# A change to a kernel

A Trainium2 kernel in raw Bass. Each change is traced through the code before it is run; then its result is given, and at the end why.

## The inputs

The reference program's inputs, by name, type and shape:

~~~text
L0_attn_x: float32 [2, 1024, 128]
L0_attn_Wq: float32 [16, 8, 8]
L0_attn_Wk: float32 [16, 8, 8]
L0_attn_Wv: float32 [16, 8, 8]
L0_attn_W_O: float32 [128, 128]
L0_ffn_Wqkv: float32 [6, 128, 3072]
L0_ffn_q_scale: float32 [6, 64]
L0_ffn_k_scale: float32 [6, 64]
L0_ffn_Wo: float32 [6, 1024, 128]
L0_ffn_ln_g: float32 [6, 128]
L0_ffn_ln_b: float32 [6, 128]
L0_ffn_W1: float32 [6, 128, 682]
L0_ffn_b1: float32 [6, 682]
L0_ffn_W2: float32 [6, 341, 128]
L0_ffn_b2: float32 [6, 128]
~~~

## The kernel

This version passes the check below. Parts that the changes do not touch are left out, as marked.

~~~python
from contextlib import ExitStack
import numpy as np
import concourse.bass as bass
from concourse import mybir
F32 = mybir.dt.float32
BF16 = mybir.dt.bfloat16
I32 = mybir.dt.int32
ALU = mybir.AluOpType
ACT = mybir.ActivationFunctionType
AX_X = mybir.AxisListType.X
P = 128
BANK = 512
PAIR = 2 * BANK
EPS = 1e-5
NORM_FLOOR = 1e-12
MASKED = -1e30
RSQRT_MAGIC = float(0x5F3759DF)
A_HEADS = 16
A_DIM = 8
A_SLOT = 32
A_PER_GROUP = P // A_SLOT
A_GROUPS = A_HEADS // A_PER_GROUP
HEADS = 16
HEAD_DIM = 64
HALF = HEAD_DIM // 2
WINDOW = 32
SIM_SCALE = 8.0
INNER = HEADS * HEAD_DIM
# ... lines 29 to 31 left out
def rotary_constants(n):
# ... lines 33 to 37 left out
    base = (half + f(0.4 * HEAD_DIM)) / f(1.4 * HEAD_DIM)
    power = (t - f(n // 2)) / f(WINDOW // 2)
    scale = np.power(base[None, :], power[:, None]).astype(f)
    cos, sin = np.cos(freqs), np.sin(freqs)
    tab_c = np.zeros((n, 2, HEAD_DIM), f)
    tab_s = np.zeros((n, 2, HEAD_DIM), f)
    for m, s in enumerate((scale, f(1.0) / scale)):
        tab_c[:, m, :HALF] = tab_c[:, m, HALF:] = cos * s
        tab_s[:, m, :HALF] = -sin * s
        tab_s[:, m, HALF:] = sin * s
    return tab_c, tab_s
def mask_constants():
    i = np.arange(P)
    ident = np.eye(P, dtype=np.float32)
    rows = np.where(i[None, :] <= i[:, None], 0.0, MASKED).astype(np.float32)
    r = (i % WINDOW)[:, None]
    k = np.arange(2 * WINDOW)[None, :]
    win = np.where((k >= r) & (k <= r + WINDOW), 0.0, MASKED).astype(np.float32)
    win0 = win.copy()
    win0[:WINDOW, :WINDOW] = MASKED
    own = (np.arange(A_HEADS * A_DIM)[None, :] // A_DIM == i[:, None] // A_DIM).astype(np.float32)
    return np.concatenate([ident, rows, rows.T, win, win0, own], axis=1)
class Once:
    def __init__(self, engine):
        self.engine, self.passed = engine, {}
    def wait_ge(self, sem, value):
        if value > self.passed.get(sem.name, 0):
            self.passed[sem.name] = value
            self.engine.wait_ge(sem, value)
class Count:
    def __init__(self):
        self.n = 0
    def up(self, by=1):
        self.n += by
        return by
SEMAPHORES = """x_in x_in1 ident_in masks_in wa_in wout_in tabs_in w0_in w1_in qk_in v_in gain0_in gain1_in ones_out
# ... lines 74 to 80 stand in the diff
    x, consts = ins["x"], ins["consts"]
    batches, seq, dim = x.shape
    layers = ins["Wqkv"].shape[0]
    tiles = seq // P
    all_tiles = batches * tiles
# ... lines 86 to 88 left out
    assert dim == P and ins["Wqkv"].shape[2] == 3 * INNER
    halves = tiles // GROUP
    n_tiles = layers * all_tiles
    n_groups = n_tiles // GROUP
    with ExitStack() as ctx:
        def sb(name, shape, dt=F32):
            return ctx.enter_context(nc.sbuf_tensor(name, shape, dt))
        S = {name: ctx.enter_context(nc.semaphore(name)) for name in SEMAPHORES}
        banks = ctx.enter_context(nc.psum_tensor("banks", [P, 4, PAIR], F32))
        ARENA = 37 * PAIR + 8
        arena = sb("arena", [P, ARENA])
# ... lines 100 to 105 left out
        ident = sb("ident", [P, P])[:, :]
        MASKS = 3 * P + 4 * WINDOW
        cst_b = sb("cst_b", [P, MASKS], BF16)
        ident_b = cst_b[:, 0:P]
        mask_rows, mask_cols = cst_b[:, P:2 * P], cst_b[:, 2 * P:3 * P]
        win_b = sb("win_b", [P, 2, 8, 2 * WINDOW], BF16)
        base_c, base_s = sb("base_c", [P, tiles, 2, HEAD_DIM]), sb("base_s", [P, tiles, 2, HEAD_DIM])
        X = sb("X", [P, all_tiles, P])
        RS = 2 * HEADS
        rs_h, rs_t, rs_g = sb("rs_h", [P, RS], I32), sb("rs_t", [P, RS]), sb("rs_g", [P, RS])
        stats = sb("stats", [P, 6])
        mean_var = sb("mean_var", [P, all_tiles, 2])
        ln_v, ln_r = sb("ln_v", [P, all_tiles]), sb("ln_r", [P, all_tiles])
        w_qkv = sb("w_qkv", [P, 3 * INNER])
        w_o = [sb(f"w_o{s}", [P, CHUNKS, P]) for s in range(2)]
        w_1 = [sb(f"w_1{s}", [P, 2 * ff]) for s in range(2)]
        w_2 = [sb(f"w_2{s}", [P, nf, P]) for s in range(2)]
        vecs = [sb(f"vecs{s}", [P, 2 + 2 * nf]) for s in range(2)]
# ... lines 124 to 130 stand in the diff
        RING = 3 * A_PER_GROUP
        a_groups = batches * A_GROUPS
        MAX_UNITS, WEIGH_UNITS = [], []
        for t in range(tiles):
# ... lines 135 to 141 left out
        units = a_groups * UNITS
        LEAD = UNITS + 8
        MAXIMA_AT, TAIL = 2, 10
        QS = [carve("A", seq // 2).bitcast(BF16) for _ in range(RING)]
        KS = [carve("A", seq // 2).bitcast(BF16) for _ in range(RING)]
# ... lines 147 to 152 left out
        m_neg = [carve("A", tiles * A_PER_GROUP).rearrange("p (t j) -> p t j", j=A_PER_GROUP) for _ in range(2)]
        M_ROWS = A_PER_GROUP * PARTS * tiles
        m_parts = [carve("A", M_ROWS // 2).bitcast(BF16).rearrange("p (j s t) -> p j s t", j=A_PER_GROUP, s=PARTS) for _ in range(2)]
        m_rows = [carve("A", P // 2).bitcast(BF16) for _ in range(2)]
        m_rest = carve("A", tiles * A_PER_GROUP).rearrange("p (j t) -> p j t", j=A_PER_GROUP)
        ones_b = carve("A", seq // 2).bitcast(BF16)
        w_rows = [carve("A", A_DIM) for _ in range(3)]
        w_out_a = carve("A", P)
        VA = carve("A", tiles * A_HEADS * A_SLOT).rearrange("p (t h d) -> p t h d", h=A_HEADS, d=A_SLOT)
        pt_ring = [carve("A", A_PER_GROUP * seq).rearrange("p (j q) -> p j q", j=A_PER_GROUP) for _ in range(2)]
# ... lines 163 to 166 left out
        cat = carve("A", all_tiles * P).rearrange("p (t d) -> p t d", d=P)
        def stack(*shape):
            flat = carve("F", int(np.prod(shape)))
            names = " ".join("abc"[:len(shape)])
            return flat.rearrange(f"p ({names}) -> p {names}", **dict(zip("abc", shape))) if len(shape) > 1 else flat
        PT = [stack(CHUNKS, P) for _ in range(2)]
        xfT = [stack(seq + 1) for b in range(batches)]
# ... lines 174 to 182 stand in the diff
        xf_n, xf_T = stack(GROUP, P), stack(GROUP * P)
        gel, uT = xf_n.rearrange("p t d -> p (t d)"), stack(nf, GROUP * P)
        YA = qk_sq.rearrange("p m (t d) -> p (m t) d", d=P)
        vw_in = [ctx.enter_context(nc.semaphore(f"vw{i}")) for i in range(3)]
        stack_in = [ctx.enter_context(nc.semaphore(f"stack{i}")) for i in range(RING)]
        rows_in = [ctx.enter_context(nc.semaphore(f"rows{i}")) for i in range(RING)]
        def of_tile(n):
            return n // all_tiles, n // tiles % batches, n % tiles
# ... lines 191 to 200 left out
        def windows_loaded(tile_count, i):
            return sum(4 * WPT - 2 * (n % tiles == 0) for n in range(i, tile_count, 3))
        last_on, pair_of, before = {}, {}, {}
        turns = Count()
        def place(use, n_pairs, *readers):
# ... lines 206 to 212 stand in the diff
        place(("a_vproj", 0), 3, "a_va", 1)
        for s in range(-LEAD, units + TAIL):
            k = s + LEAD
            if k < units:
                place(("a_sc", k), 3, "a_max", k + 1)
            g, at = divmod(k - MAXIMA_AT, UNITS)
            if at == UNITS - 1 and 0 <= g < a_groups:
                place(("a_mT", g), 3, "a_mrows", g + 1)
                if g % A_GROUPS == A_GROUPS - 3 and g // A_GROUPS + 1 < batches:
                    b = g // A_GROUPS + 1
                    place(("a_xT", b), 3, "a_xnT", b + 1)
                    for m in range(2):
                        place(("a_proj", b, m), 3, "a_rest", 2 * b + m + 1)
            if 0 <= s < units:
                place(("a_wsc", s), 3, "a_exp", s + 1)
            g, at = s // UNITS - 1, s % UNITS
            if g >= 0:
                b = g // A_GROUPS
                if at == 2 and g % A_GROUPS == A_GROUPS - 1 and b + 1 < batches:
                    place(("a_vproj", b + 1), 3, "a_va", b + 2)
                if at == 4:
# ... lines 234 to 240 stand in the diff
            if s < n_tiles and s % GROUP == 0:
                place(("xsT", s // GROUP), 4, "xs_ready", 2 * (s // GROUP) + 2)
            if 0 <= s - 7 < n_tiles:
                place(("wo", s - 7), 4, "x_attn", s - 7 + 1)
            if 0 <= s - 5 < n_tiles:
                place(("pv", s - 5), 4, "o_norm", 2 * (s - 5) + 2)
            if 0 <= s - 3 < n_tiles:
                place(("sc", s - 3), 4, "sub", s - 3 + 1)
                place(("v", s - 3), 4, "v_ready", s - 3 + 1)
            if 0 <= s - 6 < n_tiles:
                place(("oT", s - 6), 4, "ot", s - 6 + 1)
            G, k = (s - 10) // GROUP, (s - 10) % GROUP
            if s >= 10 and G < n_groups:
                if k == 0:
                    if G > 0:
                        place(("f4", G - 1), 4, "x_add", G)
                    place(("f0", G), 4, "xf_ready", 2 * G + 2)
                if k == 1:
                    place(("f1", G), 4, "xf_norm", G + 1)
                if k == 2:
                    place(("f2", G), 4, "xft", G + 1)
                if k == 3:
                    for c in range(nf):
                        place(("f3", G, c), 4, "u", nf * G + c + 1)
            if s >= 10 and G == n_groups and k == 0:
                place(("f4", G - 1), 4, "x_add", G)
            if 0 <= s - 4 < n_tiles:
                place(("pT", s - 4), 4, "pt", s - 4 + 1)
            if 0 <= s - 2 < n_tiles:
                place(("tk", s - 2), 4, "kt_ready", s - 2 + 1)
# ... lines 271 to 282 stand in the diff
                w.wait_ge(S["ident_in"], 16)
                w.wait_ge(S["x_norm"], (b + 1) * tiles)
                for t in range(tiles):
                    last = e.transpose(ps[:, P * t:P * (t + 1)], X[:, b * tiles + t, :], ident)
# ... lines 287 to 334 left out
            def a_gather(g, kt):
# ... lines 336 to 339 left out
                if kt == 0 and g:
                    w.wait_ge(S["a_acc"], g)
# ... lines 342 to 350 left out
            def a_group_out(g):
                ps = pair("a_accT", g)
                w.wait_ge(S["a_acc"], g + 1)
# ... lines 354 to 387 left out
            def shift_in(G):
                l, b, half = of_group(G)
                ps = pair("xsT", G)
                if l:
                    w.wait_ge(S["x_ff"], G - batches * halves + 1)
                for k in range(GROUP):
                    last = e.transpose(ps[:, P * k:P * (k + 1)], X[:, b * tiles + half * GROUP + k, :], ident)
                last.then_inc(S["xsT"], 1)
            def project(n):
                l, b, t = of_tile(n)
                for m in range(2):
                    ps = pair("proj", n, m)
                    w.wait_ge(S["qk_in"], 16 * (l + 1))
                    w.wait_ge(S["xs_ready"], 2 * (n // GROUP) + 2)
                    for c in range(2):
                        at = m * INNER + BANK * c
                        last = e.matmul(ps[:, BANK * c:BANK * (c + 1)], xsT[b][:, P * t:P * (t + 1)], w_qkv[:, at:at + BANK],
                                        start=True, stop=True)
                    last.then_inc(S["proj"], 1)
            def turn(n):
                for m, name in ((1, "tk"), (0, "tq")):
# ... lines 409 to 415 stand in the diff
                ps = pair("sc", n)
                for half in range(2):
                    e.matmul(ps[:, BANK * half:BANK * (half + 1)], ident_b,
                             win_b[:, int(t == 0), :, :].rearrange("p c k -> p (c k)"), start=True, stop=True)
                w.wait_ge(S["kt_ready"], n + 1)
                w.wait_ge(S["qt_ready"], n + 1)
                w.wait_ge(S["kp"], n + 1)
                for c in range(CHUNKS):
                    for half in range(2):
                        for i in range(WPT):
                            r = slice(64 * half, 64 * half + 64)
                            col = BANK * half + 2 * WINDOW * c
                            last = e.matmul(ps[WINDOW * i:WINDOW * (i + 1), col:col + 2 * WINDOW],
                                            QT[r, c, WINDOW * i:WINDOW * (i + 1)],
                                            KT[n % 2][r, c, WINDOW * i:WINDOW * (i + 2)],
# ... lines 431 to 434 left out
                w_v = w_qkv[:, 2 * INNER:3 * INNER].rearrange("p (i hp d) -> p hp i d", hp=2, d=P)
                for hp in range(2):
                    last = e.matmul(ps[:, BANK * hp:BANK * (hp + 1)], xsT[b][:, P * t:P * (t + 1)], w_v[:, hp],
                                    start=True, stop=True)
                last.then_inc(S["v_proj"], 1)
            def weights_turn(n):
                ps = pair("pT", n)
                w.wait_ge(S["ex"], n + 1)
                for c in range(CHUNKS):
                    last = e.transpose(ps[:, P * c:P * (c + 1)],
                                       PB[n % 2][:, 2 * c:2 * c + 2, :].rearrange("p h k -> p (h k)"), ident)
                last.then_inc(S["pT"], 1)
            def gather(n):
# ... lines 448 to 450 left out
                w.wait_ge(vw_in[n % 3], 16 * windows_loaded(n + 1, n % 3))
# ... lines 452 to 539 left out
        def vector_program(e):
            w = Once(e)
            ln_step, ss_step, f_step = Count(), Count(), Count()
            def ln_rsqrt(n, sem, count):
                y, v, h, t = ln_r[:, 0:n], ln_v[:, 0:n], rs_h[:, 0:n], rs_t[:, 0:n]
                w.wait_ge(sem, count.n)
                e.tensor_scalar(h, v.bitcast(I32), 1, None, ALU.logical_shift_right).then_inc(sem, count.up())
                w.wait_ge(sem, count.n)
                e.tensor_scalar(y.bitcast(I32), h, -1.0, RSQRT_MAGIC, ALU.mult, ALU.add).then_inc(sem, count.up())
                for _ in range(3):
                    w.wait_ge(sem, count.n)
                    e.tensor_tensor(t, y, y, ALU.mult).then_inc(sem, count.up())
                    w.wait_ge(sem, count.n)
                    e.scalar_tensor_tensor(out=t, in0=t, scalar=-0.5, in1=v, op0=ALU.mult, op1=ALU.mult).then_inc(sem, count.up())
                    w.wait_ge(sem, count.n)
                    e.scalar_tensor_tensor(out=y, in0=t, scalar=1.5, in1=y, op0=ALU.add, op1=ALU.mult).then_inc(sem, count.up())
                w.wait_ge(sem, count.n)
            def norm_tiles(src, dst, n, sem, count, done):
                for i in range(n):
                    w.wait_ge(sem, count.n)
                    e.bn_stats(stats[:, :], src[:, i, :]).then_inc(sem, count.up())
                    w.wait_ge(sem, count.n)
                    e.bn_aggr(mean_var[:, i, :], stats[:, :]).then_inc(sem, count.up())
                w.wait_ge(sem, count.n)
                e.tensor_scalar(ln_v[:, 0:n], mean_var[:, 0:n, 1], EPS, None, ALU.add).then_inc(sem, count.up())
                ln_rsqrt(n, sem, count)
                for i in range(n):
                    last = e.tensor_scalar(dst[:, i, :], src[:, i, :], mean_var[:, i, 0:1], ln_r[:, i:i + 1], ALU.subtract, ALU.mult)
                    if done is None or i < n - 1:
                        last.then_inc(sem, count.up())
                if done is not None:
                    last.then_inc(done, 1)
            def a_split(b, m):
                w.wait_ge(S["a_hi"], 2 * b + m + 1)
                w.wait_ge(S["a_lo"], 2 * b + m)
                e.tensor_tensor(rest, banks[:, pair_of["a_proj", b, m], :], parts[:, 0, :], ALU.subtract).then_inc(S["a_rest"], 1)
                w.wait_ge(S["a_mid"], 2 * b + m + 1)
                e.tensor_tensor(parts[:, 2, :], rest, parts[:, 1, :], ALU.subtract).then_inc(S["a_lo"], 1)
            def a_maximum(k):
# ... lines 579 to 583 left out
                e.tensor_reduce(m_neg[g % 2][:, qt, j0:j0 + many],
                                banks[:, pair_of["a_sc", k], :].rearrange("p (j n) -> p j n", j=many)[:, :, 0:n],
                                AX_X, ALU.max, negate=True).then_inc(S["a_max"], 1)
# ... lines 587 to 599 left out
            def a_group_cat(g):
# ... lines 601 to 606 left out
                e.tensor_tensor(
                    cat[:, b * tiles:(b + 1) * tiles, :].rearrange("p t (g j d) -> p t g j d", j=A_PER_GROUP, d=A_DIM)[:, :, g % A_GROUPS],
                    psv[:, :, :, 0:A_DIM], a_sum.unsqueeze(3).to_broadcast([P, tiles, A_PER_GROUP, A_DIM]),
                    ALU.mult).then_inc(S["a_cat"], 1)
            def a_output(b):
# ... lines 612 to 615 left out
                e.tensor_tensor(ya.rearrange("p t d -> p (t d)"), banks[:, pair_of["a_out", b], :],
                                xa.rearrange("p t d -> p (t d)"), ALU.add).then_inc(S["a_y"], 1)
            for b in range(batches):
                w.wait_ge(S["x_in" if b == 0 else "x_in1"], 16)
                xb = X[:, b * tiles:(b + 1) * tiles, :]
                for i in range(tiles):
                    w.wait_ge(S["ln_step"], ln_step.n)
                    e.bn_stats(stats[:, :], xb[:, i, :]).then_inc(S["ln_step"], ln_step.up())
                    w.wait_ge(S["ln_step"], ln_step.n)
                    e.bn_aggr(mean_var[:, i, :], stats[:, :]).then_inc(S["ln_step"], ln_step.up())
                w.wait_ge(S["ln_step"], ln_step.n)
                e.tensor_scalar(ln_v[:, 0:tiles], mean_var[:, 0:tiles, 1], EPS, None, ALU.add).then_inc(S["ln_step"], ln_step.up())
                ln_rsqrt(tiles, S["ln_step"], ln_step)
                for i in range(tiles):
                    e.tensor_scalar(xb[:, i, :], xb[:, i, :], mean_var[:, i, 0:1], ln_r[:, i:i + 1], ALU.subtract,
                                    ALU.mult).then_inc(S["x_norm"], 1)
                w.wait_ge(S["x_norm"], (b + 1) * tiles)
                if b == 0:
# ... lines 634 to 636 left out
                    for m in range(2):
                        at = 3 * P + 2 * WINDOW * m
                        e.tensor_copy(win_b[:, m, :, :], cst_b[:, at:at + 2 * WINDOW].unsqueeze(1).to_broadcast([P, 8, 2 * WINDOW])
# ... lines 640 to 644 left out
            for s in range(-LEAD, units + TAIL):
# ... lines 646 to 651 left out
                if at == UNITS - 1 and 0 <= g < a_groups and g % A_GROUPS == A_GROUPS - 3 and g // A_GROUPS + 1 < batches:
# ... lines 653 to 657 left out
                        a_group_cat(g)
                    if at == 9 and g % A_GROUPS == A_GROUPS - 1:
                        a_output(g // A_GROUPS)
            w.wait_ge(S["ya_out"], 16 * batches)
# ... lines 662 to 681 stand in the diff
                w.wait_ge(S["wo"], n + 1)
                if l:
                    w.wait_ge(S["x_ff"], n // GROUP - batches * halves + 1)
                e.tensor_tensor(xt, banks[:, pair_of["wo", n], 0:P], xt, ALU.add).then_inc(S["x_attn"], 1)
            def sums(n):
                w.wait_ge(S["ex"], n + 1)
                w.wait_ge(S["o_norm"], max(0, 2 * (n - 1)))
                e.tensor_reduce(sm_t[:, :], PB[n % 2], AX_X, ALU.add).then_inc(S["sm"], 1)
                w.wait_ge(S["sm"], n + 1)
                e.reciprocal(rs_o[n % 2][:, :], sm_t[:, :]).then_inc(S["recip"], 1)
            def normalise(n):
                ps = banks[:, pair_of["pv", n], :].rearrange("p (hp f i d) -> p hp f i d", hp=2, f=2, d=HEAD_DIM)
                rs = rs_o[n % 2][:, :].rearrange("p (f i hp) -> p hp f i", f=2, hp=2)
                to = O[n % 2].rearrange("p (i hp f d) -> p hp f i d", hp=2, f=2, d=HEAD_DIM)
# ... lines 696 to 698 left out
                for hp in range(2):
                    e.tensor_tensor(to[:, hp], ps[:, hp], rs[:, hp].unsqueeze(3).to_broadcast([P, 2, CHUNKS // 2, HEAD_DIM]),
                                    ALU.mult).then_inc(S["o_norm"], 1)
            def subtract(n):
                sc = banks[:, pair_of["sc", n], :].rearrange("p (h k) -> p h k", k=2 * WINDOW)
                w.wait_ge(S["sc"], n + 1)
                w.wait_ge(S["sub"], n)
                e.tensor_reduce(mx_t[:, :], sc, AX_X, ALU.max).then_inc(S["mx"], 1)
                w.wait_ge(S["mx"], n + 1)
                w.wait_ge(S["pT"], max(0, n - 1))
                w.wait_ge(S["sm"], max(0, n - 1))
                e.tensor_tensor(PB[n % 2], sc, mx_t[:, :].unsqueeze(2).to_broadcast([P, HEADS, 2 * WINDOW]), ALU.subtract
# ... lines 711 to 730 stand in the diff
                src = banks[:, pair_of["f1", G], :].rearrange("p (t d) -> p t d", d=P)
                w.wait_ge(S["f_T"], G + 1)
                w.wait_ge(S["u"], nf * G)
                norm_tiles(src, xf_n, GROUP, S["f_step"], f_step, S["xf_norm"])
                w.wait_ge(S["xf_norm"], G + 1)
            def ff_gain(G):
# ... lines 737 to 740 left out
                e.tensor_scalar(xf_T, banks[:, pair_of["f2", G], 0:BANK], vecs[l % 2][:, 0:1], vecs[l % 2][:, 1:2],
                                ALU.mult, ALU.add).then_inc(S["xft"], 1)
            def ff_gate(G):
                l, b, half = of_group(G)
                for c, n in enumerate(ff_rows):
                    w.wait_ge(S["gel"], nf * G + c + 1)
                    w.wait_ge(S["f_out"], G)
                    e.scalar_tensor_tensor(out=uT[0:n, c, :], in0=banks[0:n, pair_of["f3", G, c], 0:BANK],
                                           scalar=vecs[l % 2][0:n, 2 + c:3 + c], in1=gel[0:n, :], op0=ALU.add,
                                           op1=ALU.mult).then_inc(S["u"], 1)
            def ff_residual(G):
# ... lines 752 to 755 left out
                e.tensor_tensor(xg, banks[:, pair_of["f4", G], 0:BANK].rearrange("p (t d) -> p t d", d=P), xg,
                                ALU.add).then_inc(S["x_add"], 1)
            def nothing(G):
                pass
            for s in range(steps):
# ... lines 761 to 767 stand in the diff
                    sums(s - 4)
                if 0 <= s - 5 < n_tiles:
                    normalise(s - 5)
                if 0 <= s - 3 < n_tiles:
                    subtract(s - 3)
                if s >= 10:
                    G, k = (s - 10) // GROUP, (s - 10) % GROUP
                    if k == 0 and G > 0:
# ... lines 776 to 783 stand in the diff
                w.wait_ge(S["x_ff"], n_groups - (all_tiles - t0) // GROUP + 1)
                e.tensor_tensor(YA[:, g, :], X[:, g, :], YA[:, g, :], ALU.add).then_inc(S["final"], 1)
        def scalar_program(e):
            w = Once(e)
            def a_copy_x(b):
# ... lines 789 to 792 left out
                e.copy(xnT, banks[:, pair_of["a_xT", b], :]).then_inc(S["a_xnT"], 1)
            def a_split(b, m):
# ... lines 795 to 798 left out
                e.copy(parts[:, 0, :], banks[:, pair_of["a_proj", b, m], :]).then_inc(S["a_hi"], 1)
                w.wait_ge(S["a_rest"], 2 * b + m + 1)
                e.copy(parts[:, 1, :], rest).then_inc(S["a_mid"], 1)
            def a_copy_v(b):
# ... lines 803 to 805 left out
                e.copy(VA[:, :, :, 0:A_DIM], banks[:, pair_of["a_vproj", b], :].rearrange("p (t h d) -> p t h d", t=tiles, d=A_DIM)
                       ).then_inc(S["a_va"], 1)
            def a_maxima_rows(g):
# ... lines 809 to 811 left out
                e.copy(m_rows[g % 2][0:M_ROWS, :], banks[0:M_ROWS, pair_of["a_mT", g], 0:P]).then_inc(S["a_mrows"], 1)
            def a_exp(s):
# ... lines 814 to 817 left out
                e.activation(pt_ring[quad % 2][:, j0:j0 + many, 0:n],
                             banks[:, pair_of["a_wsc", s], :].rearrange("p (j n) -> p j n", j=many)[:, :, 0:n], ACT.Exp,
                             scale=float(A_DIM) ** -0.5).then_inc(S["a_exp"], 1)
            def a_copy_sums(g):
                w.wait_ge(S["a_gather"], (g + 1) * tiles)
                w.wait_ge(S["a_accT"], g)
                e.copy(accT, banks[:, 3, :]).then_inc(S["a_acc"], 1)
# ... lines 825 to 828 left out
            for s in range(-LEAD, units + TAIL):
                g, at = divmod(s + LEAD - MAXIMA_AT, UNITS)
                if at == UNITS - 1 and 0 <= g < a_groups:
# ... lines 832 to 846 left out
            w.wait_ge(S["zero_xs"], batches)
            def shift_in(G):
                l, b, half = of_group(G)
                c0 = half * GROUP * P
                ps = banks[:, pair_of["xsT", G], :]
                w.wait_ge(S["xsT"], G + 1)
                w.wait_ge(S["v_proj"], max(0, GROUP * (G - 2)))
                w.wait_ge(S["proj"], max(0, 2 * GROUP * (G - 2)))
                e.copy(xsT[b][0:64, c0:c0 + GROUP * P], ps[0:64, 0:GROUP * P]).then_inc(S["xs_ready"], 1)
                e.copy(xsT[b][64:P, c0 + 1:c0 + 1 + GROUP * P], ps[64:P, 0:GROUP * P]).then_inc(S["xs_ready"], 1)
            def project(n):
                raw = qk_raw[n % 2]
                for m in range(2):
                    ps = banks[:, pair_of["proj", n, m], :]
# ... lines 861 to 867 stand in the diff
            def turn(n):
                w.wait_ge(S["tk"], n + 1)
                w.wait_ge(S["sc"], max(0, n - 1))
                w.wait_ge(S["kp"], n)
                e.copy(KT[n % 2][:, :, WINDOW:WINDOW + P], banks[:, pair_of["tk", n], :].rearrange("p (c q) -> p c q", q=P)
                       ).then_inc(S["kt_ready"], 1)
                w.wait_ge(S["tq"], n + 1)
                w.wait_ge(S["sc"], n)
# ... lines 876 to 885 stand in the diff
            def weights(n):
                w.wait_ge(S["pT"], n + 1)
                w.wait_ge(S["pv"], max(0, n - 1))
                e.copy(PT[n % 2].rearrange("p c q -> p (c q)"), banks[:, pair_of["pT", n], :]).then_inc(S["pt"], 1)
            def outputs(n):
                w.wait_ge(S["oT"], n + 1)
                w.wait_ge(S["wo"], n)
                e.copy(OT.rearrange("p c q -> p (c q)"), banks[:, pair_of["oT", n], :]).then_inc(S["ot"], 1)
            def ff_shift(G):
                l, b, half = of_group(G)
                c0 = half * GROUP * P
                ps = banks[:, pair_of["f0", G], :]
                w.wait_ge(S["f_xT"], G + 1)
                w.wait_ge(S["zero_xf"], batches)
                w.wait_ge(S["f_T"], max(0, G - (1 if half else 2)))
                e.copy(xfT[b][0:64, c0:c0 + GROUP * P], ps[0:64, 0:GROUP * P]).then_inc(S["xf_ready"], 1)
                e.copy(xfT[b][64:P, c0 + 1:c0 + 1 + GROUP * P], ps[64:P, 0:GROUP * P]).then_inc(S["xf_ready"], 1)
            def ff_gelu(G):
                l, b, half = of_group(G)
                w.wait_ge(S[f"w{l % 2}_in"], 16 * (4 + 3 * nf + 1) * (l // 2 + 1))
                for c, n in enumerate(ff_rows):
# ... lines 907 to 909 left out
                    e.activation(gel[0:n, :], banks[0:n, pair_of["f3", G, c], BANK:PAIR], ACT.Gelu,
# ... lines 911 to 930 left out
        def gpsimd_program(e):
            w = Once(e)
            newton = Count()
# ... lines 934 to 937 left out
            w.wait_ge(S["wa_in"], 48)
            w.wait_ge(S["masks_in"], 16)
            for m in range(3):
# ... lines 941 to 959 stand in the diff
                e.memset(xsT[b][HEAD_DIM:P, 0:1], 0.0).then_inc(S["zero_xs"], 1)
                w.wait_ge(S["zero_xs"], b + 1)
# ... lines 962 to 968 stand in the diff
                    w.wait_ge(S["newton"], newton.n)
                    e.tensor_tensor(t, t, v, ALU.mult).then_inc(S["newton"], newton.up())
                    w.wait_ge(S["newton"], newton.n)
                    e.tensor_scalar(t, t, -0.5, 1.5, ALU.mult, ALU.add).then_inc(S["newton"], newton.up())
                    w.wait_ge(S["newton"], newton.n)
                    last = e.tensor_tensor(y, y, t, ALU.mult)
                    if i < 2:
                        last.then_inc(S["newton"], newton.up())
                        w.wait_ge(S["newton"], newton.n)
                last.then_inc(S["rn"], 1)
                w.wait_ge(S["rn"], n + 1)
            def rotate(n):
# ... lines 981 to 994 stand in the diff
                if t == 0:
                    e.memset(KT[n % 2][:, :, 0:WINDOW], 0.0).then_inc(S["kp"], 1)
                else:
                    w.wait_ge(S["kt_ready"], n)
                    e.tensor_copy(KT[n % 2][:, :, 0:WINDOW], KT[(n - 1) % 2][:, :, P:P + WINDOW]).then_inc(S["kp"], 1)
            def first_values(n):
                w.wait_ge(S["pv"], max(0, n - 2))
                for hp in range(2):
                    e.memset(Vw[n % 3][64 * hp:64 * hp + WINDOW, 0, :], 0.0).then_inc(S["vw_first"], 1)
                w.wait_ge(S["vw_first"], 2 * (n // tiles + 1))
            def ff_bias(G):
                l, b, half = of_group(G)
                xg = X[:, b * tiles + half * GROUP:b * tiles + (half + 1) * GROUP, :]
                w.wait_ge(S["x_add"], G + 1)
# ... lines 1009 to 1016 stand in the diff
                    ff_bias((s - 14) // GROUP)
# ... lines 1018 to 1026 stand in the diff
                s = l % 2
                done = S[f"w{s}_in"]
                if l >= 2:
                    w.wait_ge(S["f_out"], (l - 1) * batches * halves)
                    w.wait_ge(S["x_ff"], (l - 1) * batches * halves)
                e.dma_start(w_o[s][:, :, :], ins["Wo"][l].rearrange("(c p) d -> p c d", p=P)).then_inc(done, 16)
                e.dma_start(w_1[s][:, :], ins["W1"][l]).then_inc(done, 16)
                for c, n in enumerate(ff_rows):
                    e.dma_start(w_2[s][0:n, c, :], ins["W2"][l, P * c:P * c + n, :]).then_inc(done, 16)
                    for m in range(2):
                        at = m * ff + P * c
                        e.dma_start(vecs[s][0:n, 2 + m * nf + c:3 + m * nf + c],
                                    ins["b1"][l, at:at + n].rearrange("(p a) -> p a", a=1)).then_inc(done, 16)
                e.dma_start(vecs[s][:, 0:1], ins["ln_g"][l].rearrange("(p a) -> p a", a=1)).then_inc(done, 16)
                e.dma_start(vecs[s][:, 1:2], ins["ln_b"][l].rearrange("(p a) -> p a", a=1)).then_inc(done, 16)
                e.dma_start(b2_all[s][:, :], ins["b2"][l:l + 1, :].to_broadcast([P, P])).then_inc(done, 16)
            def load_qk(l):
                w.wait_ge(S["proj"], 2 * all_tiles * l)
                e.dma_start(w_qkv[:, 0:2 * INNER], ins["Wqkv"][l, :, 0:2 * INNER]).then_inc(S["qk_in"], 16)
            def load_v(l):
                w.wait_ge(S["v_proj"], all_tiles * l)
                e.dma_start(w_qkv[:, 2 * INNER:3 * INNER], ins["Wqkv"][l, :, 2 * INNER:3 * INNER]).then_inc(S["v_in"], 16)
            def load_gains(l):
                w.wait_ge(S["tab_s"], 2 * l)
                w.wait_ge(S["tab_c"], l)
                for m, name in enumerate(("q_scale", "k_scale")):
                    e.dma_start(qk_gain[:, m, :], ins[name][l:l + 1, :].to_broadcast([P, HEAD_DIM])).then_inc(S[f"gain{m}_in"], 16)
            def load_stacks(g):
                b = g // A_GROUPS
                for j in range(A_PER_GROUP):
# ... lines 1057 to 1062 left out
                    for s in range(PARTS):
                        rows = slice(ROWS // PARTS * s, ROWS // PARTS * (s + 1))
                        e.dma_start(QS[slot][rows, :], q[:, s:s + 1, :].to_broadcast([A_DIM, PARTS, seq])).then_inc(stack_in[slot], 16)
# ... lines 1066 to 1090 left out
            e.dma_start(ident, consts[:, 0:P]).then_inc(S["ident_in"], 16)
# ... lines 1092 to 1101 left out
            for tab, src in ((base_c, ins["tab_c"]), (base_s, ins["tab_s"])):
                e.dma_start(tab[:, :, :, :], src.rearrange("(t p) m d -> p t m d", p=P)).then_inc(S["tabs_in"], 16)
# ... lines 1104 to 1107 left out
            load_gains(0)
            for s in range(-LEAD, units + TAIL):
                g, at = divmod(s + LEAD - MAXIMA_AT, UNITS)
                if at == UNITS - 1 and 0 <= g < a_groups:
# ... lines 1112 to 1116 left out
                if g >= 0:
                    if at == 0 and g + 3 < a_groups:
# ... lines 1119 to 1121 left out
            def windows(n):
                l, b, t = of_tile(n)
                w.wait_ge(S["pv"], max(0, n - 2))
                w.wait_ge(S["v_ready"], n + 1)
# ... lines 1126 to 1134 stand in the diff
                            r = 64 * hp + WINDOW * (1 - prior)
                            e.dma_start(Vw[n % 3][r:r + WINDOW, i, :], src[:, BANK * hp:BANK * (hp + 1)]).then_inc(vw_in[n % 3], 16)
            w.wait_ge(S["ya_out"], 16 * batches)
            for s in range(steps):
                if s and s < n_tiles and s % all_tiles == 0:
                    load_qk(s // all_tiles)
                if s >= all_tiles and s < n_tiles and s % all_tiles == 3:
                    load_v(s // all_tiles)
                if 0 <= s - 3 < n_tiles:
                    windows(s - 3)
                if s >= 14 and (s - 14) % GROUP == 0:
# ... lines 1146 to 1153 stand in the diff
                b, first = divmod(t0, tiles)
                w.wait_ge(S["final"], t0 // GROUP + 1)
                e.dma_start(out[b, P * first:P * (first + GROUP), :].rearrange("(t p) d -> p t d", p=P), YA[:, t0:t0 + GROUP, :]
                            ).then_inc(S["out_done"], 16)
            w.wait_ge(S["out_done"], 16 * all_tiles // GROUP)
# ... lines 1159 to 1168 left out
def kernel(**inputs):
# ... lines 1170 to 1175 left out
    arrays["tab_c"], arrays["tab_s"] = rotary_constants(shape[1])
    ins = {n: nc.dram_tensor(n, a.shape, mybir.dt.from_np(a.dtype), kind="ExternalInput").ap() for n, a in arrays.items()}
# ... lines 1178 to 1184 left out
~~~

## The check

Each version is built for the chip and then run in the instruction-level simulator with its race detector on. The run must end, and the outputs must be finite and agree with the reference within bounds. A version can fail by a data race, a semaphore race, a deadlock, NaN or inf, wrong values, a read of memory that it has not written, or a refusal by the build. The simulator fills memory that was never written with NaN and refuses most reads of bytes that still belong to an earlier tile.

## Change 1, to the kernel above

~~~diff
--- before.py
+++ after.py
@@ -74,7 +74,7 @@
 parts0_out parts1_out xa_in rows_out ya_out ya_back out_done
 ln_step x_norm masks_b wdiag ones_set a_xT a_xnT a_proj a_hi a_rest a_mid a_lo a_vproj a_va va_set
 a_sc a_max a_mstep a_mlo a_mT a_mrows a_wsc a_exp a_gather a_acc a_accT a_recip a_cat a_out a_y
-tab_c tab_s zero_xs zero_xf xsT xs_ready proj raw sq ss_sum ss_step seed newton rn qn sw rc rot tk tq kt_ready qt_ready kp
+tab_c tab_s zero_xs zero_xf xsT xs_ready proj raw sq ss_sum ss_step seed newton rn rc sw rs rot tk tq kt_ready qt_ready kp
 sc mx sub v_proj v_ready vw_first ex sm recip pT pt pv o_norm oT ot wo x_attn
 f_xT xf_ready f_T f_step xf_norm f_nT xft h gel u f_out x_add x_ff final""".split()
 def build(nc, ins, out, scratch, parts_dram, rows_dram):
@@ -124,7 +124,7 @@
         b2_all = [sb(f"b2_all{s}", [P, P]) for s in range(2)]
         qk_gain = sb("qk_gain", [P, 2, HEAD_DIM])
         tab_cl, tab_sl = sb("tab_cl", [P, tiles, 2, HEAD_DIM]), sb("tab_sl", [P, tiles, 2, HEAD_DIM])
-        ss, rn = sb("ss", [P, 2 * HEADS]), sb("rn", [P, 2 * HEADS])
+        ss, rn = [[sb(f"{name}{i}", [P, 2 * HEADS]) for i in range(2)] for name in ("ss", "rn")]
         mx_t, sm_t, rs_o = sb("mx_t", [P, HEADS]), sb("sm_t", [P, HEADS]), [sb(f"rs_o{i}", [P, HEADS]) for i in range(2)]
         PARTS = 3
         ROWS = A_DIM * PARTS * PARTS
@@ -174,9 +174,9 @@
         PB, QT = [stack(HEADS, 2 * WINDOW) for _ in range(2)], stack(CHUNKS, P)
         xsT = [stack(seq + 1) for b in range(batches)]
         qk_raw = [stack(2, INNER) for _ in range(2)]
-        qk_sq, qk_sw, qk_rot = stack(2, INNER), stack(2, INNER), stack(2, INNER)
+        qk_sq, qk_sw, qk_rot = stack(2, INNER), stack(2, INNER), [stack(2, INNER) for _ in range(2)]
         KT = [stack(CHUNKS, WINDOW + P) for _ in range(2)]
-        V = [stack(INNER) for _ in range(3)]
+        V = [stack(INNER) for _ in range(2)]
         Vw = [stack(WPT, INNER // 2) for _ in range(3)]
         O = [stack(INNER) for _ in range(2)]
         OT = stack(CHUNKS, P)
@@ -206,7 +206,7 @@
             i = turns.n % n_pairs
             turns.up()
             pair_of[use], before[use] = i, last_on.get(i)
-            last_on[i] = readers
+            last_on[i] = [readers[k:k + 2] for k in range(0, len(readers), 2)]
         place(("a_xT", 0), 3, "a_xnT", 1)
         for m in range(2):
             place(("a_proj", 0, m), 3, "a_rest", m + 1)
@@ -234,7 +234,7 @@
                     place(("a_accT", g), 3, "a_cat", g + 1)
                 if at == 8 and g % A_GROUPS == A_GROUPS - 1:
                     place(("a_out", b), 3, "a_y", b + 1)
-        last_on[3] = ("a_acc", a_groups)
+        last_on[3] = [("a_acc", a_groups)]
         turns.n = 0
         steps = n_tiles + 7 + 5
         for s in range(steps):
@@ -271,12 +271,12 @@
                 place(("tq", s - 2), 4, "qt_ready", s - 2 + 1)
             if s < n_tiles:
                 for m in range(2):
-                    place(("proj", s, m), 4, "sq", 2 * s + m + 1)
+                    place(("proj", s, m), 4, "sq", 2 * s + m + 1, "rc", 2 * s + m + 1)
         def tensor_program(e):
             w = Once(e)
             def pair(*use):
-                if before[use]:
-                    w.wait_ge(S[before[use][0]], before[use][1])
+                for done, count in before[use] or []:
+                    w.wait_ge(S[done], count)
                 return banks[:, pair_of[use], :]
             def a_project(b):
                 ps = pair("a_xT", b)
@@ -409,7 +409,7 @@
                     ps = pair(name, n)
                     w.wait_ge(S["rot"], 2 * n + 2 - m)
                     for c in range(CHUNKS):
-                        last = e.transpose(ps[:, P * c:P * (c + 1)], qk_rot[:, m, P * c:P * (c + 1)], ident)
+                        last = e.transpose(ps[:, P * c:P * (c + 1)], qk_rot[n % 2][:, m, P * c:P * (c + 1)], ident)
                     last.then_inc(S[name], 1)
             def score(n):
                 l, b, t = of_tile(n)
@@ -662,20 +662,23 @@
             w.wait_ge(S["a_y"], batches)
             def norms(n):
                 w.wait_ge(S["sq"], 2 * n + 2)
-                w.wait_ge(S["rn"], n)
-                w.wait_ge(S["rc"], 2 * n)
-                e.tensor_reduce(ss[:, :], qk_sq.rearrange("p m (h d) -> p (m h) d", d=HEAD_DIM), AX_X, ALU.add).then_inc(S["ss_sum"], 1)
+                w.wait_ge(S["rn"], max(0, n - 1))
+                w.wait_ge(S["rot"], max(0, 2 * (n - 1)))
+                v = ss[n % 2]
+                e.tensor_reduce(v[:, :], qk_sq.rearrange("p m (h d) -> p (m h) d", d=HEAD_DIM), AX_X, ALU.add).then_inc(S["ss_sum"], 1)
                 w.wait_ge(S["ss_sum"], n + 1)
-                e.tensor_scalar(ss[:, :], ss[:, :], NORM_FLOOR ** 2, None, ALU.max).then_inc(S["ss_step"], ss_step.up())
+                e.tensor_scalar(v[:, :], v[:, :], NORM_FLOOR ** 2, None, ALU.max).then_inc(S["ss_step"], ss_step.up())
                 w.wait_ge(S["ss_step"], ss_step.n)
-                e.tensor_scalar(rs_h[:, :], ss[:, :].bitcast(I32), 1, None, ALU.logical_shift_right).then_inc(S["ss_step"], ss_step.up())
+                e.tensor_scalar(rs_h[:, :], v[:, :].bitcast(I32), 1, None, ALU.logical_shift_right).then_inc(S["ss_step"], ss_step.up())
                 w.wait_ge(S["ss_step"], ss_step.n)
-                e.tensor_scalar(rn[:, :].bitcast(I32), rs_h[:, :], -1.0, RSQRT_MAGIC, ALU.mult, ALU.add).then_inc(S["seed"], 1)
-            def add(n):
+                e.tensor_scalar(rn[n % 2][:, :].bitcast(I32), rs_h[:, :], -1.0, RSQRT_MAGIC, ALU.mult, ALU.add).then_inc(S["seed"], 1)
+            def scale(n):
+                w.wait_ge(S["rn"], n + 1)
                 for m in (1, 0):
-                    w.wait_ge(S["sw"], 4 * n + 2 * m + 2)
-                    w.wait_ge(S["rc"], 2 * n + m + 1)
-                    e.tensor_tensor(qk_rot[:, m, :], qk_rot[:, m, :], qk_sw[:, m, :], ALU.add).then_inc(S["rot"], 1)
+                    w.wait_ge(S["rs"], 2 * n + 2 - m)
+                    to = qk_rot[n % 2][:, m, :].rearrange("p (h d) -> p h d", d=HEAD_DIM)
+                    e.tensor_tensor(to, to, rn[n % 2][:, HEADS * m:HEADS * (m + 1)].unsqueeze(2).to_broadcast([P, HEADS, HEAD_DIM]),
+                                    ALU.mult).then_inc(S["rot"], 1)
             def residual(n):
                 l, b, t = of_tile(n)
                 xt = X[:, b * tiles + t, :]
@@ -711,20 +714,13 @@
                                 ).then_inc(S["sub"], 1)
             def rotate(n):
                 l, b, t = of_tile(n)
-                raw = qk_raw[n % 2]
-                w.wait_ge(S["rn"], n + 1)
-                w.wait_ge(S["raw"], 2 * n + 2)
+                w.wait_ge(S["tab_c"], l + 1)
+                w.wait_ge(S["tk"], max(0, n - 1))
+                w.wait_ge(S["tq"], max(0, n - 1))
                 for m in range(2):
-                    e.tensor_tensor(raw[:, m, :].rearrange("p (h d) -> p h d", d=HEAD_DIM),
-                                    raw[:, m, :].rearrange("p (h d) -> p h d", d=HEAD_DIM),
-                                    rn[:, HEADS * m:HEADS * (m + 1)].unsqueeze(2).to_broadcast([P, HEADS, HEAD_DIM]),
-                                    ALU.mult).then_inc(S["qn"], 1)
-                for m in range(2):
-                    w.wait_ge(S["qn"], 2 * n + m + 1)
-                    w.wait_ge(S["tab_c"], l + 1)
-                    w.wait_ge(S["tq" if m == 0 else "tk"], n)
-                    e.tensor_tensor(qk_rot[:, m, :].rearrange("p (h d) -> p h d", d=HEAD_DIM),
-                                    raw[:, m, :].rearrange("p (h d) -> p h d", d=HEAD_DIM),
+                    w.wait_ge(S["proj"], 2 * n + m + 1)
+                    e.tensor_tensor(qk_rot[n % 2][:, m, :].rearrange("p (h d) -> p h d", d=HEAD_DIM),
+                                    banks[:, pair_of["proj", n, m], :].rearrange("p (h d) -> p h d", d=HEAD_DIM),
                                     tab_cl[:, t, m, :].unsqueeze(1).to_broadcast([P, HEADS, HEAD_DIM]),
                                     ALU.mult).then_inc(S["rc"], 1)
             def ff_norm(G):
@@ -761,7 +757,7 @@
                 if 0 <= s - 1 < n_tiles:
                     norms(s - 1)
                 if 0 <= s - 2 < n_tiles:
-                    add(s - 2)
+                    scale(s - 2)
                 if 0 <= s - 7 < n_tiles:
                     residual(s - 7)
                 if 0 <= s - 4 < n_tiles:
@@ -776,8 +772,8 @@
                         ff_residual(G - 1)
                     if G < n_groups:
                         (nothing, ff_norm, ff_gain, ff_gate)[k](G)
-                if 0 <= s - 1 < n_tiles:
-                    rotate(s - 1)
+                if s < n_tiles:
+                    rotate(s)
             w.wait_ge(S["ya_back"], 16)
             for t0 in range(0, all_tiles, GROUP):
                 g = slice(t0, t0 + GROUP)
@@ -861,7 +857,6 @@
                     w.wait_ge(S["proj"], 2 * n + m + 1)
                     if n >= 2:
                         w.wait_ge(S["sw"], 4 * (n - 1))
-                        w.wait_ge(S["rc"], 2 * (n - 1))
                     e.copy(raw[:, m, :], ps).then_inc(S["raw"], 1)
                     w.wait_ge(S["ss_sum"], n)
                     e.activation(qk_sq[:, m, :], ps, ACT.Square).then_inc(S["sq"], 1)
@@ -876,10 +871,10 @@
                 e.copy(QT.rearrange("p c q -> p (c q)"), banks[:, pair_of["tq", n], :]).then_inc(S["qt_ready"], 1)
             def values(n):
                 w.wait_ge(S["v_proj"], n + 1)
-                if n >= 3:
-                    w.wait_ge(vw_in[n % 3], 16 * windows_loaded(n - 2, n % 3))
+                if n >= 2:
                     w.wait_ge(vw_in[(n - 2) % 3], 16 * windows_loaded(n - 1, (n - 2) % 3))
-                e.copy(V[n % 3], banks[:, pair_of["v", n], :]).then_inc(S["v_ready"], 1)
+                    w.wait_ge(vw_in[(n - 1) % 3], 16 * windows_loaded(n, (n - 1) % 3))
+                e.copy(V[n % 2], banks[:, pair_of["v", n], :]).then_inc(S["v_ready"], 1)
             def exponents(n):
                 w.wait_ge(S["sub"], n + 1)
                 e.activation(PB[n % 2], PB[n % 2], ACT.Exp, scale=SIM_SCALE).then_inc(S["ex"], 1)
@@ -941,19 +936,21 @@
                 e.tensor_tensor(w_diag[m].rearrange("p (h d) -> p h d", d=A_DIM), w_rows[m].unsqueeze(1).to_broadcast([P, A_HEADS, A_DIM]), own_head, ALU.mult
                                 ).then_inc(S["wdiag"], 1)
             e.memset(ones_b[0:PARTS, :], 1.0).then_inc(S["ones_set"], 1)
-            def load_tables(l):
+            def load_cos(l):
                 w.wait_ge(S["gain0_in"], 16 * (l + 1))
                 w.wait_ge(S["gain1_in"], 16 * (l + 1))
                 w.wait_ge(S["tabs_in"], 32)
                 w.wait_ge(S["rc"], 2 * all_tiles * l)
-                w.wait_ge(S["sw"], 4 * all_tiles * l)
                 e.tensor_tensor(tab_cl[:, :, :, :], base_c[:, :, :, :],
                                 qk_gain[:, :, :].unsqueeze(1).to_broadcast([P, tiles, 2, HEAD_DIM]), ALU.mult).then_inc(S["tab_c"], 1)
+            def load_sin(l):
+                w.wait_ge(S["sw"], 4 * all_tiles * l)
                 for d, o in ((0, HALF), (HALF, 0)):
                     e.tensor_tensor(tab_sl[:, :, :, d:d + HALF], base_s[:, :, :, d:d + HALF],
                                     qk_gain[:, :, o:o + HALF].unsqueeze(1).to_broadcast([P, tiles, 2, HALF]), ALU.mult
                                     ).then_inc(S["tab_s"], 1)
-            load_tables(0)
+            load_cos(0)
+            load_sin(0)
             w.wait_ge(S["ya_out"], 16 * batches)
             w.wait_ge(S["tab_s"], 2)
             for b in range(batches):
@@ -962,7 +959,7 @@
                 e.memset(xfT[b][HEAD_DIM:P, 0:1], 0.0).then_inc(S["zero_xf"], 1)
                 w.wait_ge(S["zero_xf"], b + 1)
             def norms(n):
-                y, v, t = rn[:, :], ss[:, :], rs_g[:, :]
+                y, v, t = rn[n % 2][:, :], ss[n % 2][:, :], rs_g[:, :]
                 w.wait_ge(S["seed"], n + 1)
                 for i in range(3):
                     e.tensor_tensor(t, y, y, ALU.mult).then_inc(S["newton"], newton.up())
@@ -981,14 +978,19 @@
                 l, b, t = of_tile(n)
                 raw = qk_raw[n % 2]
                 w.wait_ge(S["tab_s"], 2 * (l + 1))
-                w.wait_ge(S["rot"], 2 * n)
-                for m in range(2):
-                    w.wait_ge(S["qn"], 2 * n + m + 1)
+                w.wait_ge(S["rs"], 2 * n)
+                for m in (1, 0):
+                    w.wait_ge(S["raw"], 2 * n + m + 1)
                     for d, o in ((0, HALF), (HALF, 0)):
                         e.tensor_tensor(qk_sw[:, m, :].rearrange("p (h d) -> p h d", d=HEAD_DIM)[:, :, d:d + HALF],
                                         raw[:, m, :].rearrange("p (h d) -> p h d", d=HEAD_DIM)[:, :, o:o + HALF],
                                         tab_sl[:, t, m, d:d + HALF].unsqueeze(1).to_broadcast([P, HEADS, HALF]), ALU.mult
                                         ).then_inc(S["sw"], 1)
+                for m in (1, 0):
+                    w.wait_ge(S["sw"], 4 * n + 4 - 2 * m)
+                    w.wait_ge(S["rc"], 2 * n + m + 1)
+                    to = qk_rot[n % 2][:, m, :]
+                    e.tensor_tensor(to, to, qk_sw[:, m, :], ALU.add).then_inc(S["rs"], 1)
             def keys_before(n):
                 l, b, t = of_tile(n)
                 w.wait_ge(S["sc"], max(0, n - 1))
@@ -1009,8 +1011,12 @@
                 w.wait_ge(S[f"w{l % 2}_in"], 16 * (4 + 3 * nf + 1) * (l // 2 + 1))
                 e.tensor_tensor(xg, xg, b2_all[l % 2][:, :].unsqueeze(1).to_broadcast([P, GROUP, P]), ALU.add).then_inc(S["x_ff"], 1)
             for s in range(steps):
+                if s and s < n_tiles and s % all_tiles == 0:
+                    load_cos(s // all_tiles)
                 if 0 <= s - 1 < n_tiles:
-                    norms(s - 1)
+                    rotate(s - 1)
+                if s and s < n_tiles and s % all_tiles == 0:
+                    load_sin(s // all_tiles)
                 if 0 <= s - 3 < n_tiles and (s - 3) % tiles == 0:
                     first_values(s - 3)
                 if s >= 14 and (s - 14) % GROUP == 0 and (s - 14) // GROUP < n_groups:
@@ -1018,9 +1024,7 @@
                 if 0 <= s - 2 < n_tiles:
                     keys_before(s - 2)
                 if 0 <= s - 1 < n_tiles:
-                    rotate(s - 1)
-                if s and s < n_tiles and s % all_tiles == 0:
-                    load_tables(s // all_tiles)
+                    norms(s - 1)
         def sync_program(e):
             w = Once(e)
             def load_layer(l):
@@ -1126,9 +1130,9 @@
                 for prior in (1, 0):
                     for i in range(WPT):
                         if i >= prior:
-                            src = V[n % 3][WINDOW * (i - prior):WINDOW * (i - prior + 1), :]
+                            src = V[n % 2][WINDOW * (i - prior):WINDOW * (i - prior + 1), :]
                         elif t:
-                            src = V[(n - 1) % 3][P - WINDOW:P, :]
+                            src = V[(n - 1) % 2][P - WINDOW:P, :]
                         else:
                             continue
                         for hp in range(2):
@@ -1146,8 +1150,8 @@
                     done = (s - 14) // GROUP + 1
                     if done % (batches * halves) == 0 and done // (batches * halves) + 1 < layers:
                         load_layer(done // (batches * halves) + 1)
-                if s and s < n_tiles and s % all_tiles == 0:
-                    load_gains(s // all_tiles)
+                if s % all_tiles == 4 and s // all_tiles + 1 < layers:
+                    load_gains(s // all_tiles + 1)
             w.wait_ge(S["ss_sum"], n_tiles)
             e.dma_start(YA, scratch.rearrange("b (t p) d -> p (b t) d", p=P)).then_inc(S["ya_back"], 16)
             for t0 in range(0, all_tiles, GROUP):
~~~

### Trace

1. Hunks, in order.
- Semaphores: `qn` goes, `rs` comes; the count is unchanged.
- `ss`, `rn` become pairs.
- `qk_rot` becomes two stacks and `V` drops from three to two.
- `place` stores a list of reader pairs, `last_on[3]` follows, `proj` names `sq` and `rc`, and `pair` loops over the list.
- PE `turn` indexes `qk_rot[n % 2]`.
- Vector `norms` uses parity buffers; `add` becomes `scale`.
- Vector `rotate(s)` now reads the `proj` PSUM pair.
- Scalar `project` drops its `rc` wait; `values` uses `V[n % 2]`.
- GpSimd splits the tables into `load_cos` and `load_sin`, adds the `rs` adds, and puts `rotate` before `norms`.
- Sync indexes `V` by 2 and issues `load_gains` at `s % all_tiles == 4`.

2. Space. The transposes imply up to 8 tiles per batch; take seq 1024, batches 2, CHUNKS 8, WPT 4, nf 3. In units of PAIR, the F side is PT 2, xfT 2, PB 2, QT 1, xsT 2, qk_raw 4, qk_sq 2, qk_sw 2, qk_rot 4, KT 2.5, V 2, Vw 6, O 2, OT 1, xf_n and xf_T 1, uT 1.5. That is 37, plus 4 single columns, against `37 * PAIR + 8`. It fits by 4 columns. The arena is 151584 B. The other printed tensors (ident 512, cst_b 1024, win_b 2048, bases 8192, X 8192, rs 384, small norm tensors 280, w_qkv 12288, w_o 8192, w_1 5456, w_2 3072, vecs 64, b2 1024, gain 512, tabs 8192, ss/rn 512, mx/sm/rs_o 256) add 60200 B. The sum is 211784 B against about 212,800 B. ff and the carve body are not printed, so the sizes are inferred, but the 256 B growth leaves about 1,000 B.

3. `place`. `("sq", c, "rc", c)` slices to `[("sq", c), ("rc", c)]`; a two-item tuple gives a list of one pair. `before[use] or []` handles None. Pair 3 gets `[("a_acc", a_groups)]`. A reused proj pair therefore waits for both readers' final accesses, where `rc` is 2n+m+1 after vector `rotate`.

4. `qk_rot`. Vector rotate(n) writes slot n%2 after `tk`, `tq` ≥ n-1. For n=2 that means turn(0) has finished reading slot 0. GpSimd adds after `rc` 2n+m+1 and `sw` 4n+4-2m. With m=1 first, `sw` stands at 4n+2 after its two halves and 4n+4 after m=0, so the values match. `rs` is 2n+1 after m=1 and 2n+2 after m=0; `scale` waits 2n+2-m, the same order. `rot` then follows the order that `turn` waits for. Writing `qk_sw` again waits `rs` ≥ 2n, so the earlier adds are over.

5. `ss`, `rn`. Does norms(2) overwrite live data? It waits `rn` ≥ 1 (GpSimd norms(0) finished with ss[0]) and `rot` ≥ 2 (scale(0) finished with rn[0]). Closed. `rs_g` is single, but each GpSimd norms ends with `w.wait_ge(S["rn"], n + 1)`.

6. `rs_h` is single. The old `rn` ≥ n covered the seed read of n-1; the new one covers only n-2. Can shift(n) write before seed(n-1) has read? Before the shift, the vector engine waits `ss_sum` n+1 and then `ss_step` of its own later clamp. The Trainium skill describes the VectorE queue as strict FIFO, and a held instruction starts only after earlier ones finish. Seed(n-1) precedes the reduce whose completion is awaited, with a whole step of work between. The waits on younger completions cover this read under in-order retirement; `sums` relies on the same for `sm_t` through `ex`. Only a very strict detector would object.

7. `qk_raw`. Only GpSimd rotate reads it now. Scalar project(n) waits `sw` ≥ 4(n-1), which includes rotate(n-2). Dropping `rc` is sound because vector no longer reads raw. `raw` ≥ 2n+2 is awaited before the first swap.

8. `V` with two slots. values(2) writes slot 0, read by windows(0) and by windows(1) for its tail. It waits `windows_loaded(1, 0)` = 14 DMAs and `windows_loaded(2, 1)` = 16 DMAs, times 16. For n=9 the waits include tiles 7 and 8. The next increments on those semaphores come from windows(n+1) and windows(n+2), which need `v_ready` beyond n+1, so neither wait can be met by others. Sync windows(n-1) needs only `v_ready` n and old `pv`, so there is no cycle.

9. Tables. load_gains(1) at s=4 waits `tab_s` 2, `tab_c` 1, so both first tables have read `qk_gain`. At s=16 load_cos(1) waits gains 32 and `rc` 32, given by vector rotate(15) in step 15. GpSimd rotate(15) still uses the old `tab_sl`; then load_sin(1) waits `sw` 64. Vector rotate(16) waits `tab_c` 2. load_gains(2) waits `tab_s` 4. Closed.

10. Deadlock. In vector step s, rotate(s) is last and needs proj(s), at the end of PE step s. PE reaches it after tk/tq(s-2), needing scale(s-2), earlier in vector step s. scale needs GpSimd rotate(s-2) and norms(s-2), both in GpSimd step s-1. That norms needs the seed of vector step s-1. GpSimd rotate(s-2) needs `rc` from vector step s-2. At k=3, proj(s,0) reuses the pair of f3's third chunk and needs `u`, given by ff_gate before rotate(s). ff_bias needs ff_residual in the same step, before rotate. Scalar project(s) needs `ss_sum` s, from norms(s-1), first in vector step s. No cycle on the printed lines; the order in the PE and scalar loops is not printed.

11. Arithmetic. Scaling a head by rn after rotation equals scaling before, because rotation is linear within the head. m selects `HEADS * m` in both stages. GpSimd touches no PSUM; the vector multiply has one PSUM input and one SBUF input, which is legal.

12. The proj pair has two readers. Scalar does `e.copy(raw[:, m, :], ps)` and Square after `proj` 2n+m+1; vector reads the same pair after the same count. Nothing orders these two reads. No byte race exists, since both read and the PE waits for `sq` and `rc`. The Trainium skill's PSUM page, however, says ScalarE and VectorE reading one bank and quadrant together raise a collision on the chip. The check runs in the simulator; whether its detector counts read with read as a bank conflict is not stated. This is the one open hazard.

13. Phase change. `qk_rot` overlays attention storage. Vector reaches step 0 only after `ya_out` 16*batches and `a_y`, and rotate(0) also waits proj 1. Closed.

14. Weighing. Counts, ring depths, gains and the arena all close. The riskiest new access is vector rotate's read of the proj pair; against overwriting it is closed by `"rc", 2 * s + m + 1` in `place`, while the unordered scalar read beside it could be a bank conflict. The `rs_h` reuse is second. The forecast is a pass, with a PSUM conflict as the main alternative.

Verdict before the run: it passes the check (chance of passing: 66 in 100).

### Result

The version failed with a data race.

~~~text
PsumBankConflict: PSUM bank conflict (core 0): Activation READ(banks) and the earlier DVE READ(banks) both use PSUM bank 2, partitions 0-31, and nothing orders them: the earlier instruction is DVE instruction #310 and engine Activation is only synchronized with DVE instructions through #309.
Prior Instruction I-22530 : DVE TensorTensor wait:S[proj]>=1 out=[dt.float32@arena_set+17412:[[37896, 128], [1, 1024]]] in=[dt.float32@banks_set+1024:[[4096, 128], [1, 1024]], dt.float32@tab_cl_set:[[1024, 128], [0, 16], [1, 64]]] op=AluOpType.mult  update:S[rc]++1
Current Instruction I-28129 : ACT TensorCopy wait:S[proj]>=1 out=[dt.float32@arena_set+9220:[[37896, 128], [1, 1024]]] in=[dt.float32@banks_set+1024:[[4096, 128], [1, 1024]]]  update:S[raw]++1
~~~

## Trying a fix

Step 12 found this: DVE #310 is vector `rotate(0)`, m=0, and the Activation read is `project(0)`'s copy, both released by `proj`>=1 on bank 2. A repair here is to order the readers; vector waiting on `sq` does, and `norms(n)` needs that count next anyway.

~~~diff
--- before.py
+++ after.py
@@ -720,4 +720,5 @@
                 for m in range(2):
                     w.wait_ge(S["proj"], 2 * n + m + 1)
+                    w.wait_ge(S["sq"], 2 * n + m + 1)
                     e.tensor_tensor(qk_rot[n % 2][:, m, :].rearrange("p (h d) -> p h d", d=HEAD_DIM),
                                     banks[:, pair_of["proj", n, m], :].rearrange("p (h d) -> p h d", d=HEAD_DIM),
~~~

Square follows the copy on the scalar engine, so `sq` at 2n+m+1 ends both scalar reads before vector reads the pair. The new risk is a cycle, but the next vector call, `norms(n)`, already waits for `sq` 2n+2, and `project(n)` needs only earlier `ss_sum` and `sw`. No space or count changes. The left-out scalar loop order and a second hidden fault remain; a pass is likely. Chance of passing: 87 in 100.

The patched version failed with a data race.

~~~text
RaceCondition: Serialization hazard (Pool instruction with Q7 core 4 writing SBUF partitions 64-79 then Pool instruction with Q7 core 0 writing SBUF partitions 64-79): the earlier instruction is Pool instruction #61 and engine Pool is only synchronized with Pool instructions through #59 when the current instruction issues; two Q7 cores both reading, or both writing, the same 16 SBUF partitions at the same time can corrupt data and hang the Pool engine (seen on trn2 hardware). Make the Pool engine wait for the earlier instruction's completion before it issues the current one.
Earlier instruction:
I-31123 :  PL TensorTensor wait:S[sw]>=12 out=[dt.float32@arena_set+17412:[[37896, 128], [1, 1024]]] in=[dt.float32@arena_set+17412:[[37896, 128], [1, 1024]], dt.float32@arena_set+15364:[[37896, 128], [1, 1024]]] op=AluOpType.add  update:S[rs]++1
Current instruction:
[cut]
~~~

### A second try, on top of the first

The run shows the PSUM conflict gone; a second fault shows that it hid. Pool #61, waiting `sw`>=12, is `rotate(2)`'s m=0 add (4*2+4). At s=3 the change puts `rotate(2)` directly before `first_values(0)`, whose hp=1 memset starts at partition 64, so core 0 writes 64-79 there while core 4 may still be adding. The wait for `sw` 12 covers only through #59; nothing awaits the adds, `rs`. Formerly `norms` ended with an awaited `rn`. The current instruction is cut, so the memset is inferred. The repair must await `rs` 2(n+3) before it: `first_values(n)` runs after `rotate(n+2)`. Waiting there leaves other steps alone. Other printed partition-64 memsets, on `xsT` and `xfT`, follow a `tab_s` or `zero_xs`/`zero_xf` wait.

~~~diff
--- before.py
+++ after.py
@@ -1002,4 +1002,5 @@
                     e.tensor_copy(KT[n % 2][:, :, 0:WINDOW], KT[(n - 1) % 2][:, :, P:P + WINDOW]).then_inc(S["kp"], 1)
             def first_values(n):
+                w.wait_ge(S["rs"], 2 * min(n + 3, n_tiles))
                 w.wait_ge(S["pv"], max(0, n - 2))
                 for hp in range(2):
~~~

At s=3 the wait is for `rs` 6, the sixth add, which is #61, so every Pool instruction through #61 is complete before the memset at partition 64. After it `vw_first` is awaited already. The adds stand earlier in Pool's own program and depend on nothing behind this wait, so no cycle arises; `rs` grows only on Pool. The remaining risk is a later fault that this one hid, in the layer change or the left-out lines. Chance of passing: 86 in 100.

The patched version passed the check.

The run confirms the two waits together; the version was not run on a chip. Both cure real faults. Given up: the overlap of vector `rotate` with Scalar's two reads, while the hp=0 memset waits needlessly. The hazard message's second instruction was inferred. "needs only earlier `ss_sum` and `sw`" omits `proj`; "nothing awaits the adds" overlooks `scale` and the next `rotate`, which await `rs`.

## Why change 1 failed

The PSUM page of the Trainium skill requires accesses by two engines to one bank and quadrant to be ordered, two readers included. Before the change only Scalar read this pair; Vector `rotate` worked on `raw` in SBUF.

The second rule is in the hazard message: two Q7 cores must not both read, or both write, the same 16 partitions at once. The GPSIMD page says that consecutive Pool instructions are no barrier between cores. The cores are counted from the operand's start partition, so an operand that starts at partition 64 gives its rows to other cores than a full-height one. Before the change the adds ran on Vector, and `w.wait_ge(S["rn"], n + 1)` at the end of `norms` stood between GpSimd `rotate` of one step and `first_values` of the next.

A chip would be harmed when the PSUM reads overlap, which their shared wait allows: the PSUM page measured ScalarE-read with VectorE-read raising `PSUM_COLLISION`, mostly with wrong data. This pair was not run on a chip.

The trace in hindsight. Step 12 found the exact pair and wrote "Nothing orders these two reads", then left it open: "whether its detector counts read with read as a bank conflict is not stated". Steps 12 and 14 thereby let an unordered pair count as a likely pass, although the PSUM page, which step 12 cited, includes reads against reads. Step 3 is right about `"rc"` in `place`, but that orders only the PE's reuse, not the two readers.

Step 12's "This is the one open hazard" is false. Step 1 noted that `rotate` now stands before `norms` on GpSimd, but no step asked what the Pool engine had awaited when `first_values` starts at partition 64.

Step 6 leaned on held instructions without showing that any was held. Its `sm_t` comparison holds: `sums(n)` waits `ex` n+1, which needs `subtract(n)`, issued after the reciprocal of n-1 that reads `sm_t`; the `o_norm` wait guards `rs_o`. No run reports a fault in `rs_h`, and the patched version leaves that reuse unchanged.

The arena sums in step 2 recount correctly: the stride and the arena offsets in the messages match them.

To carry over. When a change moves an engine's read from an SBUF copy to the PSUM bank itself, list every other engine that touches that bank in the same quadrant and require that the accesses of each pair are ordered, two readers included. A list of readers that the next writer waits for does not order those readers among themselves. When calls on the Pool engine are added or reordered, check that the earlier instruction's completion is awaited before another Q7 core touches the same 16 partitions, as can happen where the operands start at different partitions.
